# A change to a kernel

A Trainium2 kernel in Tile. Each change is traced through the code before it is run; then its result is given, and at the end why.

## The inputs

From the reference program:

~~~python
kernel_name = 'mk_gnn_preln_d4_gnn_r8_f90d67'
~~~

The reference program's inputs, by name, type and shape:

~~~text
x: float32 [6250, 128]
src: int32 [100000]
dst: int32 [100000]
edge_type_32: int32 [100000]
edge_weight1: float32 [100000, 1]
L0_gnn_W_fuse: float32 [128, 256]
L0_gnn_b_fuse: float32 [128]
L0_gnn_W_in: float32 [128, 128]
L0_gnn_b_in: float32 [128]
L0_gnn_complex_weight: float32 [65, 2]
L0_gnn_alpha: float32 []
L0_gnn_gamma: float32 [128]
L0_gnn_beta: float32 [128]
L1_gnn_weight: float32 [8, 128, 128]
L1_gnn_w_comp: float32 [32, 8]
L1_gnn_bias_param: float32 [128]
L2_gnn_W_gat: float32 [128, 128]
L2_gnn_att_src: float32 [8, 16]
L2_gnn_att_dst: float32 [8, 16]
L2_gnn_b_gat: float32 [128]
L2_gnn_W1: float32 [128, 512]
L2_gnn_b1: float32 [512]
L2_gnn_W2: float32 [512, 128]
L2_gnn_b2: float32 [128]
L2_gnn_ln1_g: float32 [128]
L2_gnn_ln1_b: float32 [128]
L2_gnn_ln2_g: float32 [128]
L2_gnn_ln2_b: float32 [128]
~~~

## The kernel

This version passes the check below. Parts that the changes do not touch are left out, as marked.

~~~python
from contextlib import ExitStack
import numpy as np
import concourse.bass as bass
import concourse.tile as tile
from concourse import mybir
from concourse._compat import with_exitstack
from concourse.masks import make_identity
F32 = mybir.dt.float32
I32 = mybir.dt.int32
BF16 = mybir.dt.bfloat16
F16 = mybir.dt.float16
AF = mybir.ActivationFunctionType
OP = mybir.AluOpType
# ... lines 14 to 16 left out
N = 6250
D = 128
E = 100000
P = 125
W = N // P
EC = E // P
CH = 128
# ... lines 24 to 29 left out
H = 8
# ... lines 31 to 33 left out
NF = D // 2 + 1
D0 = D + 8
SW = D + H
K_STEPS = 10
# ... lines 38 to 42 left out
FW = 49
FN = FP * FW
GN = 4
GW = FP // GN
NG = FW * GW
GB = (NG + 127) // 128
# ... lines 49 to 53 left out
HB = 8
EP = 125
LL = 782
LP = 128
HALO = 40
LK = LL + HALO
LT = 16
RW = D + 2 * H
# ... lines 62 to 68 left out
GD = 4
GS = 7
GL = 14
DW = 40
TW = FW - DW
LE = 145
E0 = E - LP * LE
LC = 5
# ... lines 77 to 79 left out
def general(ctx: ExitStack, tc: tile.TileContext, a: dict, out: bass.AP, ident):
    nc = tc.nc
    TT, TS, STT = nc.vector.tensor_tensor, nc.vector.tensor_scalar, nc.vector.scalar_tensor_tensor
    const = ctx.enter_context(tc.tile_pool(name="gconst", bufs=1))
    dram = ctx.enter_context(tc.tile_pool(name="gdram", bufs=1, space=bass.MemoryType.DRAM))
    def row_bcast(src, n, parts=P):
# ... lines 86 to 92 left out
    def nodes(table):
        return table.rearrange("(w p) d -> p w d", p=P)
# ... lines 95 to 112 left out
        STT(dst, z, NEG_SLOPE, z, op0=OP.mult, op1=OP.max)
# ... lines 114 to 120 left out
    def gather(tile_, table, idx, k):
        nc.gpsimd.indirect_dma_start(
            out=tile_, out_offset=None, in_=table,
            in_offset=bass.IndirectOffsetOnAxis(ap=idx[:, k:k + 1], axis=0))
# ... lines 125 to 131 left out
    def put_at(acc, win, part, op=OP.add):
        at = acc[:, bass.ds(win, 1), :].rearrange("p o d -> p (o d)")
        TT(at, at, part, op)
    def aggregate(acc, table, idx, width, weight=None, tag=""):
        wins = Windows()
        with tc.tile_pool(name=f"rows{tag}", bufs=12) as rp, tc.tile_pool(name=f"hot{tag}", bufs=6) as hp, \
# ... lines 138 to 140 left out
                rows = rp.tile([CH, width], F32, name="rows")
                gather(rows, table, idx, k)
                ps = ap.tile([P, width], F32, name="part")
# ... lines 144 to 146 left out
        ps = pp.tile([D, n, P], F32, name=f"{name}_ps")
# ... lines 148 to 177 left out
    lp = early.enter_context(tc.tile_pool(name="l0", bufs=1))
# ... lines 179 to 182 left out
    with tc.tile_pool(name="sort", bufs=1) as sp, tc.tile_pool(name="sort2", bufs=2) as sp2, \
# ... lines 184 to 187 left out
        for key in ("dst", "src", "edge_type_32"):
# ... lines 189 to 208 left out
        TS(win, dst_f, float(P), None, op0=OP.is_ge)
# ... lines 210 to 224 left out
        before = sp.tile([P, P], F32, name="before")
        nc.gpsimd.memset(before, 1.0)
        nc.gpsimd.affine_select(before, before, pattern=[[1, P]], compare_op=OP.is_gt, fill=0.0,
                                base=0, channel_multiplier=-1)
        row_base = pp.tile([P, W], F32, name="row_base")
        nc.tensor.matmul(row_base, before, total, start=True, stop=True)
# ... lines 231 to 254 left out
        STT(row_i, lane, float(NK), pos_i, op0=OP.mult, op1=OP.add)
# ... lines 256 to 325 left out
    with tc.tile_pool(name="l0b", bufs=1) as bp, tc.tile_pool(name="l0w", bufs=2) as wp:
# ... lines 327 to 338 left out
        with tc.tile_pool(name="l0ps", bufs=2, space=PSUM) as pp:
# ... lines 340 to 361 left out
            for w0, n in blocks:
                cols = slice(w0 * P, (w0 + n) * P)
                nc.scalar.activation(ot[:, cols], ot[:, cols], AF.Gelu, bias=sh, scale=sc)
                ps = pp.tile([P, n, D], F32, name="back")
                for i in range(n):
                    nc.tensor.transpose(ps[:, i, :], ot[:, (w0 + i) * P:(w0 + i + 1) * P], ident)
                TT(x[:, w0:w0 + n, :], x[:, w0:w0 + n, :], ps, OP.add)
    with tc.tile_pool(name="l1", bufs=1) as bp:
        acc = bp.tile([P, W, D], F32, name="acc1")
        with tc.tile_pool(name="l1h", bufs=1) as l1h, tc.tile_pool(name="l1w", bufs=2) as wp, \
# ... lines 372 to 376 left out
            for w0, n in blocks:
                ht = transpose_windows(pp, wp, h1, w0, n, "ht1")
                for i in range(n):
                    hr = wp.tile([P, R, D], F32, name="hr")
                    for q in range(R // 4):
# ... lines 382 to 386 left out
                        else:
                            nc.scalar.copy(hr[:, 4 * q:4 * q + 4, :], ps)
# ... lines 389 to 391 left out
        aggregate(acc, table1, rel_idx, D, weight=norm, tag="1")
        TT(acc, acc, bc_row(bias1), OP.add)
        STT(x.rearrange("p w d -> p (w d)"), acc.rearrange("p w d -> p (w d)"), 0.0,
            x.rearrange("p w d -> p (w d)"), op0=OP.max, op1=OP.add)
    early.close()
    with tc.tile_pool(name="l2", bufs=1) as lp:
# ... lines 398 to 404 left out
        rows2 = {key: row_bcast(a[f"L2_gnn_{key}"], D)
                 for key in ("att_src", "att_dst", "b_gat", "b2", "ln1_g", "ln1_b", "ln2_g", "ln2_b")}
        with tc.tile_pool(name="l2a", bufs=1) as l2a:
# ... lines 408 to 413 left out
            with tc.tile_pool(name="l2h", bufs=1) as l2h, tc.tile_pool(name="l2w", bufs=2) as wp, \
# ... lines 415 to 418 left out
                for w0, n in blocks:
# ... lines 420 to 423 left out
                    nc.scalar.copy(hw[:, w0:w0 + n, :D], ps)
# ... lines 425 to 428 left out
                nc.sync.dma_start(nodes(table2), hw)
# ... lines 430 to 432 left out
                nc.tensor.transpose(low_t, low, ident[:P, :P])
# ... lines 434 to 441 left out
                nc.sync.dma_start(nodes(table2s), mx)
            wins = Windows()
            with tc.tile_pool(name="mrows", bufs=12) as rp, tc.tile_pool(name="mhot", bufs=6) as hp, \
                    tc.tile_pool(name="mdiag", bufs=3) as dp, tc.tile_pool(name="mps", bufs=3, space=PSUM) as ap:
                for k in range(NK):
                    win = wins[k]
                    rows = rp.tile([CH, H], F32, name="mrow")
                    gather(rows, table2s, src_idx, k)
                    diag = dp.tile([CH, H, CH], F32, name="diag")
                    TT(diag, ident[:, None, :].to_broadcast([CH, H, CH]),
# ... lines 452 to 464 left out
            nc.sync.dma_start(nodes(table2d), dm)
# ... lines 466 to 473 left out
        with tc.tile_pool(name="grows", bufs=12) as rp, tc.tile_pool(name="ghot", bufs=6) as hp, \
                tc.tile_pool(name="gsm", bufs=6) as sp, tc.tile_pool(name="gps", bufs=6, space=PSUM) as ap:
            for k in range(NK):
                win = wins[k]
                rows = rp.tile([CH, SW], F32, name="grow")
                ends = rp.tile([CH, 2 * H], F32, name="gend")
                gather(ends, table2d, dst_idx, k)
                gather(rows, table2, src_idx, k)
# ... lines 482 to 486 left out
                msg = rp.tile([CH, SW], F32, name="gmsg")
# ... lines 488 to 494 left out
        with tc.tile_pool(name="l2f", bufs=1) as fp, tc.tile_pool(name="l2fw", bufs=2) as wp, \
# ... lines 496 to 506 left out
            for w0, n in blocks:
                ht = transpose_windows(pp, wp, h, w0, n, "ht3")
                ff = wp.tile([D, FB, n * P], F32, name="ff")
                for f in range(FB):
                    ps = pp.tile([D, n * P], F32, name="ff_ps")
                    nc.tensor.matmul(ps, w1[:, f * D:(f + 1) * D], ht, start=True, stop=True)
                    nc.scalar.activation(ff[:, f, :], ps, AF.Relu, bias=b1[:, f:f + 1])
# ... lines 514 to 524 left out
    with tc.tile_pool(name="l3", bufs=1) as lp:
# ... lines 526 to 528 left out
        d9 = lp.tile([P, W], F32, name="d9")
        with tc.tile_pool(name="ln3", bufs=1) as lnp:
            ln_relu(lnp, h, x)
        TS(d9, dinv, 1.0 - ALPHA, None, op0=OP.mult)
        TT(acc, h, dinv[:, :, None].to_broadcast([P, W, D]), OP.mult)
        nc.sync.dma_start(nodes(table3), acc)
        TS(h, h, ALPHA, None, op0=OP.mult)
        with tc.For_i(0, K_STEPS, 1):
            aggregate(acc, table3, src_idx, D, tag="3")
            for w0 in range(0, W, 10):
                ws = slice(w0, w0 + 10)
                TT(xk[:, ws], acc[:, ws], d9[:, ws, None].to_broadcast([P, 10, D]), OP.mult)
                TT(xk[:, ws], xk[:, ws], h[:, ws], OP.add)
                TT(acc[:, ws], xk[:, ws], dinv[:, ws, None].to_broadcast([P, 10, D]), OP.mult)
                nc.sync.dma_start(nodes(table3)[:, ws], acc[:, ws])
        STT(x.rearrange("p w d -> p (w d)"), xk.rearrange("p w d -> p (w d)"), 0.0,
            x.rearrange("p w d -> p (w d)"), op0=OP.max, op1=OP.add)
        nc.sync.dma_start(nodes(out), x)
# ... lines 547 to 549 left out
def in_turn(n, *stages):
    for turn in range(n + len(stages) - 1):
        for at, stage in reversed(list(enumerate(stages))):
            if 0 <= turn - at < n:
                stage(turn - at)
def _fast(ctx, tc, a, out, pre):
    nc = tc.nc
    TT, TS, STT = nc.vector.tensor_tensor, nc.vector.tensor_scalar, nc.vector.scalar_tensor_tensor
    ident, eps, deg = pre["ident"], pre["eps"], pre["deg"]
    P, W = FP, FW
    const = ctx.enter_context(tc.tile_pool(name="fconst", bufs=1))
    dram = ctx.enter_context(tc.tile_pool(name="fdram", bufs=1, space=bass.MemoryType.DRAM))
    right = ExitStack()
    base = right.enter_context(tc.tile_pool(name="fbase", bufs=1, side="right"))
    def row_bcast(src, n, parts=P, pool=None):
        t = (pool or const).tile([parts, n], F32, name=f"row_{src.tensor.name}")
        nc.scalar.dma_start(t, bass.AP(tensor=src.tensor, offset=src.offset, ap=[[0, parts], [1, n]]))
# ... lines 567 to 571 left out
    def nodes(table):
        return table.rearrange("(w p) d -> p w d", p=P)
    full = N // P
    tail = N - full * P
    blocks = [(w, min(4, W - w)) for w in range(0, W, 4)]
    NB = len(blocks)
    def layer_norm(pool, dst, src, n, relu=False, scale=None):
# ... lines 579 to 588 left out
        if scale is not None:
            TT(v, v, scale, OP.mult)
        STT(m, mv[:, :n, 0], -1.0, v, op0=OP.mult, op1=OP.mult)
        for i in range(n):
            nc.scalar.activation(dst[:, i, :], src[:, i, :], AF.Relu if relu else AF.Identity,
                                 bias=m[:, i:i + 1], scale=v[:, i:i + 1])
    def bc_row(row, n):
        return row[:, None, :].to_broadcast([P, n, row.shape[-1]])
    def leaky(dst, z):
        STT(dst, z, NEG_SLOPE, z, op0=OP.mult, op1=OP.max)
    def gather(tile_, table, idx, k):
        nc.gpsimd.indirect_dma_start(
            out=tile_, out_offset=None, in_=table,
            in_offset=bass.IndirectOffsetOnAxis(ap=idx[:, k:k + 1], axis=0))
    def transposed(pp, sp, src, n, name):
        ps = pp.tile([D, 4, P], F32, name=f"{name}_ps")
        for i in range(n):
            nc.tensor.transpose(ps[:, i, :], src[:, i, :], ident)
        t = sp.tile([D, 4 * P], F32, name=name)
        nc.scalar.copy(t[:, :n * P], ps[:, :n, :].rearrange("d n p -> d (n p)"))
# ... lines 609 to 615 left out
    src_e = const.tile([LP, LE], I32, name="src_e")
    same_e = const.tile([LP, LE], F32, name="same_e")
    end_e = const.tile([P, TW], I32, name="end_e")
    carry_e = const.tile([P, TW], I32, name="carry_e")
# ... lines 620 to 624 left out
    x_kept = dram.tile([FN, D], F32, name="x_kept")
    z_at = [dram.tile([FN, D], F32, name=f"z_at{i}") for i in range(2)]
    z_first = dram.tile([FN, D], F32, name="z_first")
    scan3 = dram.tile([LP * LE + 1, D], F32, name="scan3")
    carry3 = dram.tile([LP + 1, D], F32, name="carry3")
    adj = dram.tile([DW, P, W * P], F8, name="adj")
# ... lines 631 to 649 left out
    reach = {step: late.tile([LP, LK], F32, name=f"reach{step}") for step in (1, 2, 4, 8)}
# ... lines 651 to 662 left out
    stats = keyp.tile([D, N // 250, 6], F32, name="stats")
# ... lines 664 to 669 left out
    nc.gpsimd.memset(x[:, full, :], 0.0)
    nc.sync.dma_start(x[:, :full, :], nodes(a["x"][0:full * P, :]))
    nc.sync.dma_start(x[:tail, full, :], a["x"][full * P:N, :])
    with tc.tile_pool(name="csr_k", bufs=1) as sp, tc.tile_pool(name="csr_kps", bufs=2, space=PSUM) as pp2:
# ... lines 674 to 681 left out
        got = sp.tile([128, GB, CH], I32, name="p_got")
        for b in range(GB):
            nc.gpsimd.indirect_dma_start(
                out=got[:, b, :], out_offset=None, in_=overlap,
                in_offset=bass.IndirectOffsetOnAxis(ap=row_i[:, b:b + 1], axis=0))
        first = sp.tile([128, GB], F32, name="p_first")
        nc.gpsimd.iota(first, pattern=[[128 * GN, GB]], base=0, channel_multiplier=GN,
                       allow_small_or_imprecise_dtypes=True)
        flat = got.rearrange("p b c -> p (b c)")
# ... lines 691 to 694 left out
        key = sp.tile(cols, F32, name="p_key")
        fl = lambda t: t.rearrange("p b c -> p (b c)")
        TS(fl(t_i), flat, 13, None, op0=OP.arith_shift_right)
        TT(loc, t_i, first[:, :, None].to_broadcast(cols), OP.subtract)
        TS(fl(ok), fl(loc), 0.0, None, op0=OP.is_ge)
        STT(fl(ok), fl(loc), float(GN), fl(ok), op0=OP.is_lt, op1=OP.mult)
        TS(fl(t_i), flat, 8191, None, op0=OP.bitwise_and)
        TS(fl(t_i), fl(t_i), 7, None, op0=OP.arith_shift_right)
        STT(fl(key), fl(t_i), float(GN), fl(loc), op0=OP.mult, op1=OP.add)
        STT(fl(key), fl(key), 1.0, fl(ok), op0=OP.add, op1=OP.mult)
        TS(fl(key), fl(key), -1.0, None, op0=OP.add)
        TS(fl(t_i), flat, FP - 1, None, op0=OP.bitwise_and)
        nc.vector.tensor_copy(fl(loc), fl(t_i))
        for b0 in range(0, GB, 4):
            n = min(4, GB - b0)
            for t, to in ((key, key_v), (loc, key_s)):
                ps = pp2.tile([CH, 4, 128], F32, name="p_ps")
                for i in range(n):
                    nc.tensor.transpose(ps[:, i, :], t[:, b0 + i, :], ident)
                nc.scalar.copy(to[:, b0 * 128:(b0 + n) * 128], ps[:, :n, :].rearrange("p b c -> p (b c)"))
    with tc.tile_pool(name="fprep", bufs=1) as qp, tc.tile_pool(name="fprep_ps", bufs=1, space=PSUM) as pq:
# ... lines 716 to 728 left out
        for half, wt in ((0, w1t), (1, w2t)):
            ps = pq.tile([D, D], F32, name="sq_ps", bufs=2)
            nc.tensor.transpose(ps, wf[:, half * D:(half + 1) * D], ident)
# ... lines 732 to 736 left out
        STT(fa, dft[:, 0, :], cw[:, 0:1], fa, op0=OP.mult, op1=OP.add)
        TS(fb, dft[:, 1, :], cw[:, 0:1], None, op0=OP.mult)
        STT(fb, dft[:, 0, :], cw[:, 1:2], fb, op0=OP.mult, op1=OP.add)
# ... lines 740 to 746 left out
        STT(w1t, ws_ps, alpha, w1t, op0=OP.mult, op1=OP.add)
        bs_ps = pq.tile([D, 1], F32, name="bs_ps")
        nc.tensor.matmul(bs_ps, filt, b_in, start=True, stop=True)
        STT(bias0, bs_ps, alpha, b_fuse, op0=OP.mult, op1=OP.add)
# ... lines 751 to 757 left out
    def chores(sp):
# ... lines 759 to 769 left out
        nc.scalar.dma_start(scan3[LP * LE:, :], zero[0:1, :D])
        nc.scalar.dma_start(carry3[0:1, :], zero[0:1, :D])
        dst_e = sp.tile([LP, LE], I32, name="dst_e")
        nc.sync.dma_start(dst_e, a["dst"][E0:].rearrange("(p k) -> p k", k=LE))
        nc.sync.dma_start(src_e, a["src"][E0:].rearrange("(p k) -> p k", k=LE))
# ... lines 775 to 778 left out
        yield
        STT(rel_l, src_l, float(R), typ_l, op0=OP.mult, op1=OP.add)
        nc.vector.memset(same[:, 0:1], 0.0)
        yield
        TT(same[:, 1:], dst_l[:, 1:], dst_l[:, :LK - 1], OP.is_equal)
        yield
# ... lines 785 to 789 left out
        for step, t in reach.items():
            TT(t[:, :LK - step], dst_l[:, step:], dst_l[:, :LK - step], OP.is_equal)
            yield
            TS(t[:, :LK - step], t[:, :LK - step], BIG, -BIG, op0=OP.mult, op1=OP.add)
        has = sp.tile([P, W], F32, name="has")
        TS(has, deg, 0.5, None, op0=OP.is_gt)
# ... lines 796 to 800 left out
        yield
# ... lines 802 to 807 left out
        for w0 in range(0, W, 7):
# ... lines 809 to 812 left out
            yield
        STT(row, row, float(HALO), last, op0=OP.mult, op1=OP.add)
# ... lines 815 to 817 left out
        yield
        nc.vector.memset(same_e[:, 0:1], 0.0)
        TT(same_e[:, 1:], dst_e[:, 1:], dst_e[:, :LE - 1], OP.is_equal)
        edge = sp.tile([P, LP - 1], F32, name="edge")
        nc.gpsimd.iota(edge, pattern=[[LE, LP - 1]], base=LE, channel_multiplier=0,
                       allow_small_or_imprecise_dtypes=True)
        at = {}
        for key in ("last", "first"):
            t = sp.tile([P, TW], F32, name=f"{key}_e")
            if key == "last":
                TS(t, pre["ends"][:, DW:], -1.0 - E0, None, op0=OP.add)
            else:
                TT(t, pre["ends"][:, DW:], deg[:, DW:], OP.subtract)
                TS(t, t, -float(E0), None, op0=OP.add)
            lane = sp.tile([P, TW], F32, name=f"lane_{key}")
            for w0 in range(0, TW, 5):
                n = min(5, TW - w0)
# ... lines 835 to 838 left out
            at[key] = t, lane
            yield
        t = at["last"][0]
        TS(t, t, -float(LP * LE), None, op0=OP.add)
        TT(t, t, has[:, DW:], OP.mult)
        TS(end_e, t, float(LP * LE), None, op0=OP.add)
        t = at["first"][1]
        TT(t, at["last"][1], t, OP.is_gt)
        TT(carry_e, t, at["last"][1], OP.mult)
        yield
        for r in range(R):
            TS(wr[:, r, :], basis[:, 0, :], comp[:, r * B:r * B + 1], None, op0=OP.mult)
            for b in range(1, B):
                STT(wr[:, r, :], basis[:, b, :], comp[:, r * B + b:r * B + b + 1], wr[:, r, :],
                    op0=OP.mult, op1=OP.add)
            yield
    with tc.tile_pool(name="bxs", bufs=1) as bx, tc.tile_pool(name="bps", bufs=2, space=PSUM) as bps, \
            tc.tile_pool(name="dps", bufs=2, space=PSUM) as dps, \
            tc.tile_pool(name="ops", bufs=1, space=PSUM) as ops, ExitStack() as building:
        xs = bx.tile([P, W, 3, D], BF16, name="xs0")
        eye = bx.tile([P, P], BF16, name="eye")
        nc.vector.tensor_copy(eye, ident)
# ... lines 861 to 865 left out
        def parted(b):
# ... lines 867 to 869 left out
            to = xs[:, w0:w0 + n]
            nc.scalar.copy(to[:, :, 0, :], h)
            TT(r1, h, to[:, :, 0, :], OP.subtract)
            nc.scalar.copy(to[:, :, 1, :], r1)
# ... lines 874 to 882 left out
        def dense(ps, stag, wins):
            for s in wins:
                nc.tensor.matmul(ps, stag[:, s, :], xs[:, s].rearrange("p t d -> p (t d)"),
                                 start=(s == 0), stop=(s == W - 1))
        agg = {}
        def finish(w, ps):
# ... lines 889 to 892 left out
            STT(t, ps[:, D:2 * D], rc[:, w:w + 1], t, op0=OP.mult, op1=OP.add)
            STT(t, ps[:, 2 * D:3 * D], rc[:, w:w + 1], t, op0=OP.mult, op1=OP.add)
            if w % 4 == 3 or w == W - 1:
# ... lines 896 to 901 left out
                for i in range(N // 250):
# ... lines 903 to 909 left out
        behind = None
        for w in range(W + 1):
            if w < W:
                stag = bst.tile([P, W, P], F8, name="stag")
            if behind is not None:
                ps_d = dps.tile([P, 3 * D], F32, name="dense0")
            for q in range(GW // 4):
                if w < W:
# ... lines 918 to 924 left out
                    for i in range(4):
                        at = (4 * q + i) % HB
                        nc.tensor.matmul(ps[:, i // 2, (i % 2) * HG:(i % 2 + 1) * HG], s[:, at // 2, :, at % 2],
                                         v[:, at // 2, :, at % 2], start=True, stop=True)
                    for i in range(2):
                        at = (4 * q + 2 * i) * GN
                        nc.scalar.activation(stag[:, :, at:at + 2 * GN].rearrange("p s (g d) -> p g s d", g=2),
                                             ps[:, i, :2 * HG].rearrange("p (g s d) -> p g s d", g=2, d=GN), AF.Copy,
                                             accum_out=lane_sum[:, g // 2 + i:g // 2 + i + 1], saturate=False)
                if behind is not None:
                    per = (W + GW // 4 - 1) // (GW // 4)
                    dense(ps_d, behind, range(q * per, min(W, (q + 1) * per)))
                if q % 4 == 3:
                    next(between, None)
            if behind is not None:
                finish(w - 1, ps_d)
            if w < W:
                if w < DW:
# ... lines 943 to 946 left out
                behind = stag
        for _ in between:
# ... lines 949 to 952 left out
        nc.tensor.transpose(most_t, most, ident)
# ... lines 954 to 966 left out
    with tc.tile_pool(name="fl1w", bufs=2) as wp, tc.tile_pool(name="fl1hr", bufs=3) as hp, \
# ... lines 968 to 970 left out
        def gelu_back(b):
            w0, n = blocks[b]
            cols = slice(w0 * P, (w0 + n) * P)
            nc.scalar.activation(long[:, cols], long[:, cols], AF.Gelu, bias=sh, scale=sc)
            ps = pp.tile([P, 4, D], F32, name="back", bufs=2)
            for i in range(n):
                nc.tensor.transpose(ps[:, i, :], long[:, (w0 + i) * P:(w0 + i + 1) * P], ident)
# ... lines 978 to 984 left out
        def relations(b):
            w0, n = blocks[b]
            for i in range(n):
                hr = hp.tile([P, R, D], F32, name="hr")
                for q in range(R // 4):
# ... lines 990 to 994 left out
                    else:
                        nc.scalar.copy(hr[:, 4 * q:4 * q + 4, :], ps)
# ... lines 997 to 999 left out
    with tc.tile_pool(name="fl1r", bufs=4) as rp:
        before = None
        for k0 in range(0, LK, LT):
            n = min(LT, LK - k0)
            rows = rp.tile([LP, LT, D], F32, name="rows1")
            for t in range(n):
                k = k0 + t
                gather(rows[:, t, :], table1, rel_l, k)
                nc.scalar.activation(rows[:, t, :], rows[:, t, :], AF.Copy, scale=norm_l[:, k:k + 1])
                if k:
                    prev = rows[:, t - 1, :] if t else before[:, LT - 1, :]
                    STT(rows[:, t, :], prev, same[:, k:k + 1], rows[:, t, :], op0=OP.mult, op1=OP.add)
            before = rows
            nc.sync.dma_start(lanes(scan1)[:, k0:k0 + n, :], rows[:, :n, :])
    l2 = ExitStack()
    l2p = l2.enter_context(tc.tile_pool(name="fl2", bufs=1, side="right"))
    hw = l2p.tile([P, W, SW], F32, name="hw")
    a_d = l2p.tile([P, W, H], F32, name="a_d")
    own = l2p.tile([P, W, H], F32, name="own")
# ... lines 1019 to 1025 left out
    for i, key in enumerate(("ln1_g", "ln1_b")):
        nc.scalar.dma_start(ln1[:, i:i + 1], a[f"L2_gnn_{key}"].rearrange("(p o) -> p o", o=1))
    rows2 = {key: row_bcast(a[f"L2_gnn_{key}"], D, pool=l2p)
             for key in ("att_src", "att_dst", "b_gat", "ln2_g", "ln2_b")}
    wg = l2p.tile([D, SW + H], F32, name="wg")
    nc.sync.dma_start(wg[:, :D], a["L2_gnn_W_gat"])
    with tc.tile_pool(name="fl2w", bufs=2) as wp, tc.tile_pool(name="fl2ps", bufs=2, space=PSUM) as pp:
        for i, att in enumerate(("att_src", "att_dst")):
# ... lines 1034 to 1037 left out
        got, ht2 = {}, {}
        def take1(b):
            w0, n = blocks[b]
            got[b] = wp.tile([P, 4, D], F32, name="got1", bufs=4)
            for i in range(n):
                gather(got[b][:, i, :], scan1, end_row, w0 + i)
        def end1(b):
            w0, n = blocks[b]
            g = got[b][:, :n, :]
            TT(g, g, bc_row(bias1, n), OP.add)
            xb = x[:, w0:w0 + n, :].rearrange("p w d -> p (w d)")
            STT(xb, g.rearrange("p w d -> p (w d)"), 0.0, xb, op0=OP.max, op1=OP.add)
# ... lines 1050 to 1055 left out
        def rows_2(b):
# ... lines 1057 to 1060 left out
            nc.scalar.copy(hw[:, w0:w0 + n, :], ps[:, :n, :SW])
            nc.vector.tensor_copy(a_d[:, w0:w0 + n, :], ps[:, :n, SW:SW + H])
            nc.sync.dma_start(nodes(table2)[:, w0:w0 + n, :], hw[:, w0:w0 + n, :])
        def scatter_2(b):
            w0, n = blocks[b]
            for w in range(w0, w0 + n):
# ... lines 1067 to 1069 left out
                tc.declare_no_dep(st.ins, group="begin", reason="rows differ")
                tc.add_to_no_dep_group("begin", st.ins)
        in_turn(NB, take1, end1, norm2, turn2, rows_2, scatter_2)
    with tc.tile_pool(name="fl2d", bufs=1) as l2d, tc.tile_pool(name="fl2r", bufs=4) as rp, \
# ... lines 1074 to 1079 left out
        before = up = None
        for k0 in range(0, LK, LT):
            n = min(LT, LK - k0)
            ks = slice(k0, k0 + n)
            rows = rp.tile([LP, LT, RW], F32, name="rows2")
            for t in range(n):
                gather(rows[:, t, :SW], table2, src_l, k0 + t)
            by_head = lambda t: t[:, :H * (n + 1)].rearrange("p (h t) -> p h t", h=H)
            cut_h = sp.tile([LP, H * (LT + 1)], F32, name="cut2")
            nc.scalar.copy(by_head(cut_h), cut[:, k0 // LT, None, :n + 1].to_broadcast([LP, H, n + 1]))
            zt_flat = sp.tile([LP, H * (LT + 1)], F32, name="zt2")
            zt = by_head(zt_flat)
            if k0:
# ... lines 1093 to 1105 left out
            step = 1
            while step < n:
                far = sp.tile([LP, LT, H], F32, name="far2")
                TT(far[:, :n - step], top[:, step:], reach[step][:, k0:k0 + n - step, None].to_broadcast(
                    [LP, n - step, H]), OP.add)
                TT(top[:, :n - step], top[:, :n - step], far[:, :n - step], OP.max)
                step *= 2
# ... lines 1113 to 1119 left out
            if k0:
                less = sp.tile([LP, H], F32, name="less2")
                TS(less, top_before[:, :, LT], cut[:, k0 // LT, 1:2], None, op0=OP.add)
# ... lines 1123 to 1125 left out
                TT(carry[:, :D].rearrange("p (h c) -> p h c", h=H),
                   before[:, LT - 1, :D].rearrange("p (h c) -> p h c", h=H),
                   less[:, :, None].to_broadcast([LP, H, C]), OP.mult)
                TT(carry[:, D:], before[:, LT - 1, D:SW], less, OP.mult)
                TT(rows[:, 0, :SW], rows[:, 0, :SW], carry, OP.add)
            for t in range(1, n):
                STT(rows[:, t, :SW], rows[:, t - 1, :SW], same[:, k0 + t:k0 + t + 1], rows[:, t, :SW],
                    op0=OP.mult, op1=OP.add)
            before = rows
            nc.sync.dma_start(lanes(scan2)[:, ks, :], rows[:, :n, :])
        TT(own, hw[:, :, D:], a_d, OP.add)
        leaky(own, own)
# ... lines 1138 to 1141 left out
    parts = [last.enter_context(tc.tile_pool(name="fl3x0", bufs=1)).tile([P, W, 2, D], F32R, name="xr0")]
    with tc.tile_pool(name="fl2f", bufs=2) as fp, tc.tile_pool(name="fl2fps", bufs=1, space=PSUM) as pp, \
            tc.tile_pool(name="fl2fps2", bufs=2, space=PSUM) as pp2:
        got, fac, h1, ht3, ffs, us, z0 = ({} for _ in range(7))
        shape4 = lambda n: [P, n, H, C]
        def take2(b):
            w0, n = blocks[b]
            got[b] = fp.tile([P, 4, RW], F32, name="got2", bufs=3)
            for i in range(n):
                gather(got[b][:, i, :], scan2, end_row, w0 + i)
        def weigh(b):
            w0, n = blocks[b]
            g, o = got[b][:, :n, :], own[:, w0:w0 + n, :]
# ... lines 1155 to 1164 left out
        def attend(b):
# ... lines 1166 to 1169 left out
            for dst, src, i in ((u, got[b][:, :n, :D], 0), (v, hw[:, w0:w0 + n, :D], 1)):
# ... lines 1171 to 1178 left out
        def inner(b):
            n = blocks[b][1]
            ps = pp.tile([D, 4, P], F32, name="ht3_ps")
            for i in range(n):
                nc.tensor.transpose(ps[:, i, :], h1[b][:, i, :], ident)
            ht = ht3[b] = fp.tile([D, 4 * P], F32, name="ht3")
            nc.scalar.activation(ht[:, :n * P], ps[:, :n, :].rearrange("d n p -> d (n p)"), AF.Identity,
                                 bias=ln1[:, 1:2], scale=ln1[:, 0:1])
            ff = ffs[b] = fp.tile([D, FB, 4 * P], F32, name="ff")
            for f in range(FB):
                ps = pp2.tile([D, 4 * P], F32, name="ff_ps")
                nc.tensor.matmul(ps[:, :n * P], w1[:, f * D:(f + 1) * D], ht[:, :n * P], start=True, stop=True)
                nc.scalar.activation(ff[:, f, :n * P], ps[:, :n * P], AF.Relu, bias=b1[:, f:f + 1])
        def outer(b):
            n = blocks[b][1]
            po = pp2.tile([D, 4 * P], F32, name="fo_ps")
            for f in range(FB):
                nc.tensor.matmul(po[:, :n * P], w2[:, f, :], ffs[b][:, f, :n * P], start=(f == 0), stop=(f == FB - 1))
            ut = fp.tile([D, 4 * P], F32, name="u2t")
            STT(ut[:, :n * P], po[:, :n * P], b2, ht3[b][:, :n * P], op0=OP.add, op1=OP.add)
            us[b] = pp2.tile([P, 4, D], F32, name="u2_ps")[:, :n, :]
            for i in range(n):
                nc.tensor.transpose(us[b][:, i, :], ut[:, i * P:(i + 1) * P], ident)
        def norm4(b):
            w0, n = blocks[b]
            t = fp.tile([P, 4, D], F32, name="n4")[:, :n, :]
            layer_norm(fp, t, us[b], n)
            TT(t, t, bc_row(rows2["ln2_g"], n), OP.mult)
            xb = x[:, w0:w0 + n, :]
            TT(xb, xb, t, OP.add)
            nc.sync.dma_start(nodes(x_kept)[:, w0:w0 + n, :], xb)
        def norm5(b):
            w0, n = blocks[b]
            z0[b] = fp.tile([P, 4, D], F32, name="z0")[:, :n, :]
            layer_norm(fp, z0[b], x[:, w0:w0 + n, :], n, relu=True, scale=dinv[:, w0:w0 + n])
        def part5(b):
            w0, n = blocks[b]
            t = fp.tile([P, 4, D], F32, name="z_hi")[:, :n, :]
            TS(t.bitcast(I32), z0[b].bitcast(I32), -4096, None, op0=OP.bitwise_and)
            nc.scalar.copy(parts[0][:, w0:w0 + n, 0, :], t)
            TT(parts[0][:, w0:w0 + n, 1, :], z0[b], t, OP.subtract)
            nc.sync.dma_start(nodes(z_at[0])[:, w0:w0 + n, :], z0[b])
            t = fp.tile([P, 4, D], F32, name="z_al")[:, :n, :]
            TS(t, z0[b], ALPHA, None, op0=OP.mult)
            nc.sync.dma_start(nodes(z_first)[:, w0:w0 + n, :], t)
        in_turn(NB, take2, weigh, attend, norm3, inner, outer, norm4, norm5, part5)
    l2.close()
    mid.close()
    right.close()
    d9 = const.tile([P, W], F32, name="d9")
    back = const.tile([P, W], F32, name="back3")
    TT(d9, dinv, dinv, OP.mult)
    TS(d9, d9, 1.0 - ALPHA, None, op0=OP.mult)
# ... lines 1232 to 1297 stand in the diff
        nc.sync.dma_start(am[:, :, :wide * P],
# ... lines 1299 to 1364 stand in the diff
    nc = tc.nc
    TT, TS, STT = nc.vector.tensor_tensor, nc.vector.tensor_scalar, nc.vector.scalar_tensor_tensor
    const = ctx.enter_context(tc.tile_pool(name="pre", bufs=1))
    dram = ctx.enter_context(tc.tile_pool(name="pre_dram", bufs=1, space=bass.MemoryType.DRAM))
    ident = const.tile([128, 128], F32, name="ident_p")
    make_identity(nc, ident)
    eps = const.tile([128, 1], F32, name="eps_p")
    nc.vector.memset(eps, EPS)
    deg = const.tile([FP, FW], F32, name="deg")
    ends = const.tile([FP, FW], F32, name="ends")
    iota_s = const.tile([CH, FP, 2], BF16, name="iota_s")
    nc.gpsimd.iota(iota_s, pattern=[[1, FP], [0, 2]], base=0, channel_multiplier=0,
                   allow_small_or_imprecise_dtypes=True)
    flag = const.tile([1, 1], I32, name="flag")
    redo = const.tile([1, 1], I32, name="redo")
    packed = dram.tile([E + EPAD], I32, name="packed")
    overlap = dram.tile([OVR, CH], I32, name="overlap")
    starts = dram.tile([NG], F32, name="starts")
    with tc.tile_pool(name="csr", bufs=1) as sp, tc.tile_pool(name="csr2", bufs=4) as sp2, \
            tc.tile_pool(name="csr_ps", bufs=1, space=PSUM) as pp, \
            tc.tile_pool(name="csr_ps2", bufs=2, space=PSUM) as pp2:
        dst_i = sp.tile([EP, EC], I32, name="p_dst")
        src_i = sp.tile([EP, EC], I32, name="p_src")
        next_i = sp.tile([EP, EC], I32, name="p_next")
        line = a["dst"]
        nc.sync.dma_start(dst_i, line.rearrange("(p c) -> p c", c=EC))
        nc.scalar.dma_start(src_i, a["src"].rearrange("(p c) -> p c", c=EC))
        nc.vector.memset(next_i, N)
        nc.sync.dma_start(next_i[:EP - 1], line[1:1 + (EP - 1) * EC].rearrange("(p c) -> p c", c=EC))
        nc.sync.dma_start(next_i[EP - 1:EP, :EC - 1], line[1 + (EP - 1) * EC:E].rearrange("(o c) -> o c", o=1))
        pk = sp.tile([EP, EC], I32, name="p_pk")
        TS(pk, dst_i, 13, None, op0=OP.logical_shift_left)
        TT(pk, pk, src_i, OP.bitwise_or)
        nc.sync.dma_start(packed[0:E].rearrange("(p c) -> p c", c=EC), pk)
        rest = sp.tile([16, EPAD // 16], I32, name="p_rest")
        nc.vector.memset(rest, 8191 << 13)
        nc.scalar.dma_start(packed[E:E + EPAD].rearrange("(p c) -> p c", p=16), rest)
# ... lines 1402 to 1428 left out
        nc.tensor.transpose(deg_ps, cnt, ident[:FW, :FW])
# ... lines 1430 to 1434 left out
        before = sp.tile([FW, FW], F32, name="p_before")
        nc.gpsimd.memset(before, 1.0)
        nc.gpsimd.affine_select(before, before, pattern=[[1, FW]], compare_op=OP.is_gt, fill=0.0,
                                base=0, channel_multiplier=-1)
        base_ps = pp2.tile([FW, 1], F32, name="p_ps")
        nc.tensor.matmul(base_ps, before, run[:, FP - 1:FP], start=True, stop=True)
# ... lines 1441 to 1445 left out
        nc.tensor.transpose(end_ps, end, ident[:FW, :FW])
# ... lines 1447 to 1459 left out
        STT(over, most, float(HALO) + 0.5, over, op0=OP.is_gt, op1=OP.max)
        least = sp.tile([FW, 1], F32, name="p_least")
        nc.gpsimd.memset(least, float(E0) - 0.5)
        nc.gpsimd.affine_select(least, least, pattern=[[0, 1]], compare_op=OP.is_ge, fill=-1.0,
                                base=-DW, channel_multiplier=1)
# ... lines 1465 to 1467 left out
        nc.tensor.transpose(bad_t, bad, ident[:EP, :EP])
        sums = sp.tile([1, 2], F32, name="p_sums")
        nc.vector.tensor_reduce(sums[:, 0:1], bad_t, AX.X, OP.max)
        over_t = pp2.tile([1, FW], F32, name="p_ps")
        nc.tensor.transpose(over_t, over, ident[:FW, :FW])
        nc.vector.tensor_reduce(sums[:, 1:2], over_t, AX.X, OP.max)
        worst = sp.tile([1, 1], F32, name="p_worst")
        nc.vector.tensor_reduce(worst, sums, AX.X, OP.max)
        TS(flag, worst, 0.5, None, op0=OP.is_lt)
        TS(redo, worst, 0.5, None, op0=OP.is_ge)
    _, (go,) = nc.values_load_multi_w_load_instructions(
        flag[0:1, 0:1], engines=list(ENGINES), min_val=0, max_val=1,
        skip_runtime_bounds_check_because="it is a comparison's result")
    pre = dict(ident=ident, eps=eps, deg=deg, ends=ends, iota_s=iota_s, overlap=overlap, starts=starts, redo=redo)
    with tc.If(go):
        fast(tc, a, out, pre)
    _, (again,) = nc.values_load_multi_w_load_instructions(
        redo[0:1, 0:1], engines=list(ENGINES), min_val=0, max_val=1,
        skip_runtime_bounds_check_because="it is a comparison's result")
    with tc.If(again):
        general(tc, a, out, ident)
# ... lines 1489 to 1493 left out
_OUTS = [((N, D), 'float32')]
def _dft_constants():
# ... lines 1496 to 1499 left out
    scale = np.full((NF, 1), 2.0 / D)
    scale[[0, NF - 1]] = 1.0 / D
    return np.stack([np.cos(angle), s], axis=1).astype(np.float32), scale.astype(np.float32)
def build(arrays_in):
    import concourse.bacc as _bacc
    nc = _bacc.Bacc("TRN2", target_bir_lowering=False, num_devices=1)
    arrays, args = {}, {}
    dft, scale = _dft_constants()
    for name, v in [*((n, arrays_in[n]) for n in _INS), ("dft", dft), ("dft_scale", scale)]:
        v = np.ascontiguousarray(v)
        arrays[f"in_{name}_dram"] = v
        args[name] = nc.dram_tensor(f"in_{name}_dram", v.shape, mybir.dt.from_np(v.dtype), kind="ExternalInput").ap()
    (shape, dtype), = _OUTS
    out = nc.dram_tensor("out_0_dram", shape, mybir.dt.from_np(np.dtype(dtype)), kind="ExternalOutput").ap()
    with tile.TileContext(nc) as tc:
        gnn4_kernel(tc, args, out)
# ... lines 1516 to 1521 left out
~~~

## The check

Each version is built for the chip and then run in the instruction-level simulator with its race detector on. The run must end, and the outputs must be finite and agree with the reference within bounds. A version can fail by a data race, a semaphore race, a deadlock, NaN or inf, wrong values, a read of memory that it has not written, or a refusal by the build. The simulator fills memory that was never written with NaN and refuses most reads of bytes that still belong to an earlier tile. Tile gives a tile its slot at its first write; tiles of one tag take their slots in the order in which the code first writes them, while other ready work may be reordered; a deadlock over slots is found when the kernel is built.

## Change 1, to the kernel above

~~~diff
--- before.py
+++ after.py
@@ -1232,66 +1232,57 @@
     nc.vector.reciprocal(back, dinv)
     parts.append(last.enter_context(tc.tile_pool(name="fl3x1", bufs=1)).tile([P, W, 2, D], F32R, name="xr1"))
     ap, cp, yp, sp, rp, ep = (last.enter_context(tc.tile_pool(name=f"fl3{k}", bufs=n))
-                              for k, n in (("a", 3), ("c", 3), ("y", 2), ("s", 2), ("r", 6), ("e", 2)))
+                              for k, n in (("a", 3), ("c", 3), ("y", 2), ("s", 2), ("r", 5), ("e", 2)))
     pp = last.enter_context(tc.tile_pool(name="fl3ps", bufs=3, space=PSUM))
     pt = last.enter_context(tc.tile_pool(name="fl3pt", bufs=2, space=PSUM))
-    def next_rows(step, w0, n, sums):
-        first = sp.tile([P, GD, D], F32, name="first3")[:, :n, :]
-        nc.sync.dma_start(first, nodes(z_first)[:, w0:w0 + n, :])
-        z = sp.tile([P, GD, D], F32, name="z3")[:, :n, :]
-        for i in range(n):
-            STT(z[:, i, :], sums[:, i, :], d9[:, w0 + i:w0 + i + 1], first[:, i, :], op0=OP.mult, op1=OP.add)
-        if step < K_STEPS - 1:
-            nc.sync.dma_start(nodes(z_at[(step + 1) % 2])[:, w0:w0 + n, :], z)
-            new = parts[(step + 1) % 2][:, w0:w0 + n]
-            t = sp.tile([P, GD, D], F32, name="split_t")[:, :n, :]
+    plan = []
+    def then(time, do, *args):
+        plan.append((time, len(plan), do, args))
+    def rows_behind(time, step, w0, n, at):
+        out_at, kind = step == K_STEPS - 1, "t" if n == 3 else ""
+        pool, wide = (ep, 3) if n == 3 else (sp, GD)
+        z_to, new = z_at[(step + 1) % 2], parts[(step + 1) % 2][:, w0:w0 + n]
+        def fetch():
+            at["first"] = pool.tile([P, wide, D], F32, name=f"first3{kind}")
+            nc.sync.dma_start(at["first"], nodes(z_first)[:, w0:w0 + n, :])
+        def scale():
+            z = at["z"] = at["more"] if kind else pool.tile([P, wide, D], F32, name="z3")
+            for i in range(n):
+                STT(z[:, i, :], at["sums"][:, i, :], d9[:, w0 + i:w0 + i + 1], at["first"][:, i, :],
+                    op0=OP.mult, op1=OP.add)
+            t = at["t"] = at["own"] if kind else pool.tile([P, wide, D], F32, name="split_t")
+            if out_at:
+                nc.sync.dma_start(t, nodes(x_kept)[:, w0:w0 + n, :])
+                return
             TS(t.bitcast(I32), z.bitcast(I32), -4096, None, op0=OP.bitwise_and)
-            nc.scalar.copy(new[:, :, 0, :], t)
             TT(new[:, :, 1, :], z, t, OP.subtract)
-            return
-        xb = sp.tile([P, GD, D], F32, name="split_t")[:, :n, :]
-        nc.sync.dma_start(xb, nodes(x_kept)[:, w0:w0 + n, :])
-        for i in range(n):
-            nc.scalar.activation(z[:, i, :], z[:, i, :], AF.Relu, scale=back[:, w0 + i:w0 + i + 1])
-        TT(xb, xb, z, OP.add)
-        m = min(n, full - w0)
-        nc.sync.dma_start(nodes(out[0:full * P, :])[:, w0:w0 + m, :], xb[:, :m, :])
-        if m < n:
-            nc.sync.dma_start(out[full * P:N, :], xb[:tail, m, :])
-    def gathers(step):
-        for k0 in range(0, LE, LC):
-            rows = rp.tile([LP, LC, D], F32, name="rows3")
-            for t in range(LC):
-                gather(rows[:, t, :], z_at[step % 2], src_e, k0 + t)
-            yield rows
-    def running(k0, rows, before):
-        for t in range(LC):
-            if k0 + t:
-                prev = rows[:, t - 1, :] if t else before[:, LC - 1, :]
-                STT(rows[:, t, :], prev, same_e[:, k0 + t:k0 + t + 1], rows[:, t, :], op0=OP.mult, op1=OP.add)
-        nc.sync.dma_start(scan3[0:LP * LE].rearrange("(p k) d -> p k d", k=LE)[:, k0:k0 + LC, :], rows)
-        if k0 + LC == LE:
-            nc.sync.dma_start(carry3[1:LP + 1, :], rows[:, LC - 1, :])
-    def fetched(step, w0):
-        own, got, more = (ep.tile([P, 3, D], F32, name=f"{k}3") for k in ("own", "got", "more"))
-        nc.sync.dma_start(own, nodes(z_at[step % 2])[:, w0:w0 + 3, :])
-        for i in range(3):
-            gather(got[:, i, :], scan3, end_e, w0 - DW + i)
-            gather(more[:, i, :], carry3, carry_e, w0 - DW + i)
-        return own, got, more
-    def gathered_rows(step, w0, own, got, more):
-        TT(got, got, more, OP.add)
-        TT(got, got, own, OP.add)
-        next_rows(step, w0, 3, got)
+        def keep():
+            if out_at:
+                for i in range(n):
+                    nc.scalar.activation(at["z"][:, i, :], at["z"][:, i, :], AF.Relu,
+                                         scale=back[:, w0 + i:w0 + i + 1])
+            else:
+                nc.scalar.copy(new[:, :, 0, :], at["t"])
+        def store():
+            if not out_at:
+                nc.sync.dma_start(nodes(z_to)[:, w0:w0 + n, :], at["z"])
+                return
+            xb = at["t"]
+            TT(xb, xb, at["z"], OP.add)
+            m = min(n, full - w0)
+            nc.sync.dma_start(nodes(out[0:full * P, :])[:, w0:w0 + m, :], xb[:, :m, :])
+            if m < n:
+                nc.sync.dma_start(out[full * P:N, :], xb[:tail, m, :])
+        then(time - 3, fetch)
+        then(time, scale)
+        then(time + 0.6, keep)
+        then(time + (1.2 if out_at else 0.5), store)
     order = [(g, c) for c0, c1 in ((0, 5), (5, 7)) for g in (0, 1) for c in range(c0, c1)]
     order += [(g, c) for g in range(2, DW // GD) for c in range(7)]
     NP = len(order)
-    pieces = [(step, g, c) for step in range(K_STEPS) for g, c in order]
     loads, casts, sums = {}, {}, {}
-    def load(n):
-        step, g, c = pieces[n]
-        if c not in (0, 2, 4, 5):
-            return
+    def load(key):
+        step, g, c = key
         s0 = c * GS
         wide = GS if c == 4 else 2 * GS
         am = ap.tile([P, GD, 2 * GS * P], F8, name="am")
@@ -1299,66 +1290,83 @@
                           adj[g * GD:(g + 1) * GD, :, s0 * P:(s0 + wide) * P].rearrange("w p c -> p w c"))
         for i in range(wide // GS):
             loads[step, g, c + i] = am[:, :, i * GS * P:(i + 1) * GS * P]
-    def cast(n):
-        ar = cp.tile([P, GS, GD, P], F32R, name="ar")
-        frm = loads.pop(pieces[n]).rearrange("p w (s c) -> p s w c", c=P)
+    def cast(key, n):
+        ar = casts[key] = cp.tile([P, GS, GD, P], F32R, name="ar")
+        frm = loads.pop(key).rearrange("p w (s c) -> p s w c", c=P)
         if n % 3 == 2:
             nc.vector.tensor_copy(ar, frm)
         else:
             nc.scalar.copy(ar, frm)
-        casts[n] = ar
-    def product(n):
-        step, g, c = pieces[n]
-        if c == 0:
+    def product(key, i0, i1):
+        step, g, c = key
+        if c == 0 and i0 == 0:
             sums[g] = pp.tile([D, GD * P], F32, name="dense3")
-        ps, ar, xs = sums[g], casts.pop(n), parts[step % 2]
-        for i in range(GS):
+        for i in range(i0, i1):
             s = c * GS + i
             for part in range(2):
-                nc.tensor.matmul(ps, xs[:, s, part, :], ar[:, i].rearrange("p w c -> p (w c)"),
+                nc.tensor.matmul(sums[g], parts[step % 2][:, s, part, :], casts[key][:, i].rearrange("p w c -> p (w c)"),
                                  start=(s == 0 and part == 0), stop=(s == W - 1 and part == 1))
-        if c == 6:
-            y = yp.tile([D, GD * P], F32, name="y3")
-            nc.scalar.copy(y, ps)
-            return step, g, y
-    def turned(step, g, y):
-        yt = pt.tile([P, GD, D], F32, name="yt3")
+    def evict(g, at):
+        at["y"] = yp.tile([D, GD * P], F32, name="y3")
+        nc.scalar.copy(at["y"], sums[g])
+    def turn_back(at):
+        at["sums"] = pt.tile([P, GD, D], F32, name="yt3")
         for i in range(GD):
-            nc.tensor.transpose(yt[:, i, :], y[:, i * P:(i + 1) * P], ident)
-        next_rows(step, g * GD, GD, yt)
+            nc.tensor.transpose(at["sums"][:, i, :], at["y"][:, i * P:(i + 1) * P], ident)
+    def collect(step, k, tiles):
+        tiles[k] = rp.tile([LP, LC, D], F32, name="rows3")
+        for t in range(LC):
+            gather(tiles[k][:, t, :], z_at[step % 2], src_e, k * LC + t)
+    def run_on(k, tiles):
+        for t in range(LC):
+            col = k * LC + t
+            if col:
+                prev = tiles[k][:, t - 1, :] if t else tiles[k - 1][:, LC - 1, :]
+                STT(tiles[k][:, t, :], prev, same_e[:, col:col + 1], tiles[k][:, t, :], op0=OP.mult, op1=OP.add)
+    def put_down(k, tiles):
+        nc.sync.dma_start(scan3[0:LP * LE].rearrange("(p k) d -> p k d", k=LE)[:, k * LC:(k + 1) * LC, :], tiles[k])
+        if (k + 1) * LC == LE:
+            nc.sync.dma_start(carry3[1:LP + 1, :], tiles[k][:, LC - 1, :])
+    def fetch_ends(w0, at):
+        at["got"], at["more"] = (ep.tile([P, 3, D], F32, name=f"{k}3") for k in ("got", "more"))
+        for i in range(3):
+            gather(at["got"][:, i, :], scan3, end_e, w0 - DW + i)
+            gather(at["more"][:, i, :], carry3, carry_e, w0 - DW + i)
+    def fetch_own(step, w0, at):
+        at["own"] = ep.tile([P, 3, D], F32, name="own3")
+        nc.sync.dma_start(at["own"], nodes(z_at[step % 2])[:, w0:w0 + 3, :])
+    def add_up(at):
+        TT(at["got"], at["got"], at["more"], OP.add)
+        TT(at["got"], at["got"], at["own"], OP.add)
+        at["sums"] = at["got"]
+    for step in range(K_STEPS):
+        for at, (g, c) in enumerate(order):
+            n, key = step * NP + at, (step, g, c)
+            if c in (0, 2, 4, 5):
+                then(n - 4.8, load, key)
+            then(n - 2, cast, key, n)
+            then(n, product, key, 0, 3)
+            then(n + 0.45, product, key, 3, GS)
+            if c == 6:
+                state = {}
+                then(n + 1, evict, g, state)
+                then(n + 1.4, turn_back, state)
+                rows_behind(n + 1.75, step, g * GD, GD, state)
+        tiles, n = {}, step * NP
+        for k in range(LE // LC):
+            there = n + 1.91 * k + 6.5
+            then(there - 8, collect, step, k, tiles)
+            then(there, run_on, k, tiles)
+            then(there + 0.8, put_down, k, tiles)
+        for j in range(TW // 3):
+            state, w0, there = {}, DW + 3 * j, n + 65.2 + 2.3 * j
+            then(there - 3.2, fetch_ends, w0, state)
+            then(there - 2.5, fetch_own, step, w0, state)
+            then(there, add_up, state)
+            rows_behind(there + 0.05, step, w0, 3, state)
     with tc.manual_schedule():
-        AHEAD, LOAD_AHEAD = 2, 5
-        for n in range(LOAD_AHEAD):
-            load(n)
-        for n in range(AHEAD):
-            cast(n)
-        group, before, incoming, come, fetching = None, None, None, [], []
-        for n, (step, g, c) in enumerate(pieces):
-            at = n % NP
-            if n + LOAD_AHEAD < len(pieces):
-                load(n + LOAD_AHEAD)
-            if n + AHEAD < len(pieces):
-                cast(n + AHEAD)
-            behind = group
-            group = product(n)
-            if behind is not None:
-                turned(*behind)
-            if fetching and at in (66, 68, 0):
-                gathered_rows(*fetching.pop(0))
-            if at == 0:
-                incoming, come, tiles = gathers(step), [], 0
-            if come and 1.95 * (come[0][0] // LC) + 5.5 <= at:
-                k0, rows = come.pop(0)
-                running(k0, rows, before)
-                before = rows
-            while tiles < LE // LC and 1.95 * tiles <= at + 5:
-                come.append((tiles * LC, next(incoming)))
-                tiles += 1
-            if at in (62, 64, 66):
-                w0 = DW + 3 * (at - 62) // 2
-                fetching.append((step, w0) + fetched(step, w0))
-        turned(*group)
-        gathered_rows(*fetching.pop(0))
+        for _, _, do, args in sorted(plan, key=lambda p: p[:2]):
+            do(*args)
     last.close()
 @with_exitstack
 def gnn4_kernel(ctx: ExitStack, tc: tile.TileContext, a: dict, out: bass.AP):
~~~

### Trace

1. The diff, hunk by hunk.
- Pool `fl3r` (tag `rows3`) goes from 6 buffers to 5. The other SBUF pools and the PSUM pools `fl3ps` (3) and `fl3pt` (2) keep their counts.
- `next_rows` becomes `rows_behind`, planned as `fetch`, `scale`, `keep` and `store`. For n == 3 it uses `ep` with a new tag `first3t`, and reuses `more` as z and `own` as t.
- `gathers`, `running`, `fetched` and `gathered_rows` become `collect`, `run_on`, `put_down`, `fetch_ends`, `fetch_own` and `add_up`. They touch `z_at`, `scan3`, `carry3`.
- `load`, `cast` and `product` take keys. `product` is split at 3 of 7 windows. The y3 copy at the end of `product` becomes `evict`, and `turned` becomes `turn_back`.
- The piece loop is replaced by a list sorted on time, issued inside `tc.manual_schedule()`.

2. Constants. DW = 40 and GD = 4 give 10 groups of 7 pieces, so NP = 70. LE = 145 and LC = 5 give 29 row tiles. TW = 9 gives three j. In `order`, group 0 ends at index 11, group 1 at 13, group 2 at 20 and group 9 at 69.

3. Do the `am` slots (3) still close? Group-of-seven loads sit at m - 4.8. The load for index 5 is at 0.2 and takes the slot of the load for index 0, whose last reader is the cast of index 1 at -1. Index 7 loads at 2.2, after cast 3 at 1. Index 9 loads at 4.2, after cast 4 at 2. Index 10 loads at 5.2, after cast 6 at 4. Index 12 loads at 7.2, after cast 8 at 6. Every slot has its last reader earlier in the list.

4. `ar` has 3 slots: the cast for n + 3 is at n + 1, and the last product of n is at n + 0.45. Both halves of `product` share one start flag (s == 0, part 0) and one stop flag (s == 48, part 1), in ascending order. `dense3` occupies 4*128*4 = 2048 bytes, one bank, and only two groups are open at once. `evict` at n + 1 follows the second half at n + 0.45. This accumulation closes.

5. `rows3` with 5 slots. Tile k is last read by `run_on(k+1)` at there_k + 1.91, while tile k + 5 is first written at there_k + 9.55 - 8 = there_k + 1.55. Is that a slot cycle? The gather on the gpsimd queue has to wait for a vector instruction that comes later in the list. The old code had the same shape: tile 6 was gathered at at = 7, and `running` of tile 1 came at at = 8. The actual cycle test is whether vector work in that 0.36 gap needs a later gpsimd instruction. `run_on(k+1)` needs tiles k and k + 1, both collected long before. The group's `scale` needs tensor output and `first3`. `add_up` at 65.2 needs the gathers at 62.0, and the last collect of the step is at 51.98. No edge leads back, so this is a stall only.

6. End windows. `there` is 65.2, 67.5 and 69.8. `fetch_ends` comes at 62.0, 64.3 and 66.6; the last `put_down` is at 59.98 + 0.8 = 60.78, so `scan3` and `carry3` are complete. With 2 slots, j = 2 takes j = 0's `more3` at 66.6, after its store at 65.75, or 66.45 in the last step. `own3` for j = 2 comes at 67.3 and `first3t` at 66.85, against last reads at 65.85 (66.45 in the last step) and 65.25. All close.

7. Names: `at["more"]`, `at["own"]`, `at["first"]` and `at["sums"]` are each set before `scale`. `tiles` and `state` are passed as arguments, so rebinding does no harm. `add_up` reads `more` before `scale` overwrites it.

8. `parts` across steps. Product (step+1, 0, 5) reads windows 35 to 41 at n + 80, and `keep` of group 9 is at n + 71.35. Product (step+1, 0, 0) at n + 70 reads windows 0 to 6, written by groups 0 and 1 from about n + 12.75 on. The matmul side reads finished rows.

9. The gather side across steps. `collect` reads `z_at[step % 2]` at `there - 8` = n + 1.91k - 1.5. For step 1 (n = 70) that gives k = 0 at 68.5, k = 1 at 70.41 and k = 2 at 72.32. Who writes `z_at[1]`, and when? Step 0's `store` does, at time + 0.5. Group 8 is at 62 + 1.75 + 0.5 = 64.25. Group 9 is at 69 + 1.75 + 0.5 = 71.25. End window j = 1 is at 67.5 + 0.05 + 0.5 = 68.05, and j = 2 at 70.35.

10. So k = 0 of step 1 is issued before the stores of windows 36 to 39 and 46 to 48, and k = 1 still before windows 36 to 39. The removed code had these waits: at at = 0, `turned(*behind)` and `gathered_rows` came before the `while tiles` gathers. Does some dependency restore the order? Dependencies follow the traced order, so the later store only waits for the earlier gather (write after read). Nothing makes the gather wait for a store traced after it. Hence no data race arises; the contents are simply not there yet.

11. What do those bytes hold? In step 1 they are rows of `z_at[1]`, a DRAM tile created by `dram.tile([FN, D], ...)`. The printed lines write `z_at[0]` in `part5` and `z_at[1]` only from step 0's stores. No printed line fills `z_at[1]` earlier; parts of `chores` are left out. Never-written memory is NaN. The first two tiles gather 10 columns on 128 lanes, 1280 edge sources, and 7 of 49 windows are missing at k = 0. With ordinary sources, many gathers hit them.

12. Does a NaN get masked? `run_on` computes prev * `same_e` + rows, and NaN times 0 stays NaN, so it runs down the rest of the lane, into `scan3`, `got`, `z`, `parts` and the output. In later steps the rows would be stale values from two steps back, also wrong.

13. Space: `rows3` gives back 2560 bytes and `first3t` adds 2*1536 = 3072, a net +512. The printed fl3 pools total 100352 + 21504 + 43008 + 4096 + 12288 + 12800 + 12288 = 206336 bytes, against about 212992 usable by the Trainium skill's SBUF page. The constant pools are partly left out, so 6656 bytes of room cannot be fully checked.

14. Weighing. The space sum is open, but growth is small. The certain fault on every schedule is `collect` at -1.5, ahead of the previous step's last stores at 70.35 and 71.25. It should be met first at step 1, as NaN from unwritten `z_at[1]` rows. The cause is a read of unwritten DRAM (near to G), and the expected symptom is NaN on the way to the output. If an unseen line filled `z_at[1]`, it would show as wrong values.

Verdict before the run: it produces NaN or inf (chance of passing: 4 in 100).

### Result

The version produced NaN or inf.

~~~text
NonfiniteError: z_at1_1203 has 1920 nan elements, 11.71875% of the runs that the gather moves
~~~

## Trying a fix

Steps 9 to 11 found this: `z_at1_1203` is `z_at[1]`, gathered by step 1's early `collect` calls. The 1920 NaN elements are 15 rows of 128, out of 128 gathered. A repair must place `collect` behind the previous step's last `store`, at n + 1.25.

~~~diff
--- before.py
+++ after.py
@@ -1356,5 +1356,5 @@
         for k in range(LE // LC):
             there = n + 1.91 * k + 6.5
-            then(there - 8, collect, step, k, tiles)
+            then(max(there - 8, n + 1.3), collect, step, k, tiles)
             then(there, run_on, k, tiles)
             then(there + 0.8, put_down, k, tiles)
~~~

Tiles 0 and 1 are now collected at n + 1.3, after the previous step's stores at n + 0.35 and n + 1.25; tile 2 stays at n + 2.32. Their `run_on` calls come at n + 6.5 and later. No buffer is added, and the five `rows3` slots are free of the previous step's readers by then. What remains is a second fault that the NaN hid, such as a value error; the traced orders of `scan3`, `parts` and the end windows show none. Chance of passing: 91 in 100.

The patched version passed the check.

The run confirms that the moved `collect` calls close the fault and that no second fault shows; the patched version was not run on a chip. The patch cures it: both early tiles are now traced behind every `store` they read. It gives up their lead, 2.8 and 0.89 in list time, in step 0 too, where `part5` has already filled `z_at[0]`. No other printed line needs mending.

## Why change 1 failed

A gather waits only for stores traced before it; this follows from the code's order, and the unwritten-memory rule from the stated check. Before the change, the old loop's order at `at == 0` put every store of the previous step ahead of the new step's gathers. A chip would be harmed too (not run): in the code the gather takes old DRAM contents in step 1 and values from two steps back later.

The trace in hindsight. The forecast was right, by the right cause. Steps 9 and 10 decided it: they set the early `collect` times against the last `store` times and saw that a later-traced store cannot hold an earlier gather. Step 10 also named correctly what protected the old loop.

Step 11 rested on left-out lines of `chores`; the message settles that some rows of `z_at[1]` were unwritten. Step 13 left the SBUF sum open; the version reached simulation, so it fits. Step 12's spread to the output was never reached, because the check stopped at the gather. The stall of step 5 closed no cycle, and the patched version passed with the same five `rows3` slots.

To carry over. When a loop is turned into a time-sorted issue list, compare each read time at a step boundary, lead included, with the times at which the step before writes the bytes that are read, for every buffer that one step writes and the next reads. A reader traced before a write gets no wait for that write.
